# A change to a kernel

A Trainium2 kernel in raw Bass. Each change is traced through the code before it is run; then its result is given, and at the end why.

## The inputs

From the reference program:

~~~python
kernel_name = 'mk_adaln_ffn_d2_seqx_r8_23f270'
~~~

The reference program's inputs, by name, type and shape:

~~~text
x: float32 [2, 512, 128]
cond_1024: float32 [2, 128]
mask_Bx1x1xS_ff0: float32 [2, 1, 1, 512]
L0_cond_c_attn_w: float32 [128, 384]
L0_cond_c_attn_b: float32 [384]
L0_cond_c_proj_w: float32 [128, 128]
L0_cond_c_proj_b: float32 [128]
L0_cond_uk_w: float32 [128, 128]
L0_cond_uk_b: float32 [128]
L0_cond_uv_w: float32 [128, 128]
L0_cond_uv_b: float32 [128]
L0_ffn_expert_tokens: float32 [8, 128]
L0_ffn_W1: float32 [8, 128, 512]
L0_ffn_b1: float32 [8, 512]
L0_ffn_W2: float32 [8, 512, 512]
L0_ffn_b2: float32 [8, 512]
L0_ffn_W3: float32 [8, 512, 128]
L0_ffn_b3: float32 [8, 128]
L1_cond_weight: float32 [1, 128, 128, 1]
L1_ffn_gate_w: float32 [128, 8]
L1_ffn_c_fc: float32 [8, 128, 512]
L1_ffn_fc_bias: float32 [8, 1, 512]
L1_ffn_c_proj: float32 [8, 512, 128]
L1_ffn_proj_bias: float32 [8, 1, 128]
~~~

## The kernel

This version passes the check below. Parts that the changes do not touch are left out, as marked.

~~~python
from contextlib import ExitStack
import concourse.bass as bass
from concourse import mybir
ALU = mybir.AluOpType
ACT = mybir.ActivationFunctionType
F32 = mybir.dt.float32
BF16 = mybir.dt.bfloat16
F16 = mybir.dt.float16
I32 = mybir.dt.int32
U32 = mybir.dt.uint32
AX_X = mybir.AxisListType.X
P = 128
B, S, D = 2, 512, 128
R = S // P
H, HD = 16, 8
G = 4
NG = H // G
KC = S // P
E = 8
HID = 512
HC = HID // P
# ... lines 22 to 30 left out
IMG = 32
LEAD = 7
GATHERED = 3
SLOTS0 = B * S
NB = (2 * B * S + E * (P - 1) + LEAD) // P
CAP = int(1.25 * B * S * 2 / E)
CT = -(-CAP // P)
LAST = CAP - (CT - 1) * P
# ... lines 39 to 41 left out
IN_UP = 16.0
W_UP = 128.0
DOWN = 1.0 / (IN_UP * W_UP)
PRODUCTS = ((0, 0), (0, 1), (1, 0))
W_TILES = HC * HC + 2 * HC
PAIRS = E // 2
# ... lines 48 to 55 stand in the diff
    3 * E * HC + 5, 3 * E * HC + 5 + E)
N_ROWS = ROW_IMG + B
# ... lines 58 to 63 left out
UNITS = score_units()
# ... lines 65 to 68 left out
def build(nc, x, cond, mask, attn_w, attn_b, proj_w, proj_b, uk_w, uk_b, uv_w, uv_b,
          et, W1, b1, W2, b2, W3, b3, l1w, gate_w, c_fc, fc_b, c_proj, pr_b, out):
    ctx = ExitStack()
    with ctx:
        def dram(name, shape, dt):
            return nc.dram_tensor(name, shape, dt).ap()
        def sem(name):
            return ctx.enter_context(nc.semaphore(name))
        q_rows_d = [dram(f"q_rows{b}", (ROWS, H, S), BF16) for b in range(B)]
# ... lines 78 to 86 stand in the diff
            early = sb("early", [P, 4, H, 32], F32, pre)
            hsel, place, onec, vplace = (early[:, n] for n in range(4))
            k32 = sb("k32", [P, B, IMG + S], F32, pre)
            xT = sb("xT", [P, B, S], F32, pre)
            q32 = sb("q32", [P, B, S], F32, pre)
# ... lines 92 to 103 left out
        zeros = w2_sb[HC - 1][1][:, 2 * 2 * HID:]
        w1_all = [sb(f"w1_sb{q}", [P, E * HID], F16) for q in range(2)]
        w1_sb = [[w1_all[q][:, m * E * P:(m + 1) * E * P] for q in range(2)] for m in range(HC)]
        w_ring = [sb(f"w_ring{n}", [P, E * P]) for n in range(W_RING)]
        x_sb = sb("x_sb", [P, B, R, D])
        sent = sb("sent", [P, B, 2, R, D + 1])
        ident = sb("ident", [P, P])
# ... lines 111 to 118 left out
        iota_e = sb("iota_e", [P, R, E])
        base0 = sb("base0", [P, E])
# ... lines 121 to 131 stand in the diff
        oh = sb("oh", [P, 2, B, R, E])
        ohsum = sb("ohsum", [P, B, R, E])
        cnt = sb("cnt", [P, 2, B, E])
        cntb = sb("cntb", [P, 2, B, E], BF16)
        rank = sb("rank", [P, 2, B, R, E])
# ... lines 137 to 145 stand in the diff
        sel = sb("sel", [P, B, R, E])
        slot_no = sb("slot_no", [P, CAP], F16)
# ... lines 148 to 187 left out
        prb_sb = sb("prb_sb", [P, E, D])
        back = sb("back", [P, 2, B, R, D])
        early0 = back[:, :, :, :, :].rearrange("p k b r d -> p (k b r d)").bitcast(F16)
        onehot0 = early0[:, 0:GATHERED * B * R * P].rearrange("p (i q n) -> p i q n", i=GATHERED, q=B * R)
        xg_lead = early0[:, GATHERED * B * R * P:GATHERED * (B * R * P + 2 * D + 2)].rearrange(
# ... lines 193 to 199 stand in the diff
            xgT = sb("xgT", [P, 2, 2, P], F16, f0)
            h32 = sb("h32", [P, 2, HID], F32, f0)
            z32 = sb("z32", [P, HID], F32, f0)
# ... lines 203 to 220 stand in the diff
        (x_in, rows_in, wqkv_in, uk_in, cond_in, mask_in, misc_in, b3_in, w_hi, w_lo, l1w_in,
         zero_out, zero0_out) = sems(
            "x_in rows_in wqkv_in uk_in cond_in mask_in misc_in b3_in w_hi w_lo l1w_in "
            "zero_out zero0_out")
        w_in = [sem(f"w_in{n}") for n in range(W_RING)]
        pool_step, dve_step, act_step, ident_ready, consts, zeroed = sems(
            "pool_step dve_step act_step ident_ready consts zeroed")
        (xT_done, xT_ready, cols_done, cols_ready, img_done, qkv_done, qkv_ready, hi_ready,
         mid_ready, parts_ready, v_done, v_ready, simg_done, simg_ready, vimg_done, vimg_ready,
         var_ready, sqrt_ready, wc_ready, wcT_done, wcT_ready, mask_ready, kbd_ready, vplace_ready) = sems(
# ... lines 231 to 233 left out
        rows_out = [sem(f"rows_out{n}") for n in range(2 * B)]
        fill_ready, filled, trimmed, masked, wqk_ready, own_ready = sems(
            "fill_ready filled trimmed masked wqk_ready own_ready")
        a_done, a_used, m_parts, s_done, exp_done, cut_ready, pv_done, o_ready, cnt_ready, slot_ready, tab_ready = sems(
            "a_done a_used m_parts s_done exp_done cut_ready pv_done o_ready cnt_ready slot_ready tab_ready")
        qk_in = [sem(f"qk_in{n}") for n in range(SLOTS)]
        max_in = [sem(f"max_in{n}") for n in range(SLOTS)]
        sent0, tx_done, xgT_ready, mm1_done, gelu1_done, h1_ready, mm2_done, gelu2_done, h2_ready, \
            mm3_done, y_ready = sems(
                "sent0 tx_done xgT_ready mm1_done gelu1_done h1_ready mm2_done gelu2_done h2_ready "
                "mm3_done y_ready")
        hi1_ready, hi2_ready, z_copied, tz_done = sems("hi1_ready hi2_ready z_copied tz_done")
        xg_in = [sem(f"xg_in{n}") for n in range(2)]
# ... lines 247 to 263 stand in the diff
            def step(ins):
                nonlocal steps
                steps += 1
                ins.then_inc(stepped, 1)
                eng.wait_ge(stepped, steps)
# ... lines 269 to 292 left out
        def merged(one, two):
            at = sorted([(i / len(one), 0, p) for i, p in enumerate(one)]
# ... lines 295 to 298 left out
        for n in range(groups + LAG):
            first = a_pieces(n) if n < groups + 1 else []
            if n == groups:
                first = first + tail(0)
# ... lines 303 to 308 left out
        def bank(n):
            return pair[n // 2][:, n % 2, :] if n < 4 else single[n - 4][:, :]
        FC_BANKS = (2, 3, 6, 7)
        XC_BANKS = ((0, 1), (4, 5))
# ... lines 313 to 323 left out
        def table(eng, row, first, n):
            _, values = nc.values_load_multi_w_load_instructions(
# ... lines 326 to 346 left out
        def _(sp):
# ... lines 348 to 368 left out
            def store_parts(b):
                for i in range(2):
                    n = 2 * b + i
                    rows = (k_rows_d if i else q_rows_d)[b].rearrange("(c d) h t -> (d h) c t", d=HD)
                    width = IMG + S if i else S
# ... lines 374 to 423 left out
            def load_block(i, first):
                s = i % 2
                sp.wait_ge(xgT_ready, i - 1)
                sp.dma_start(xg[:, s], x0_d[bass.ds(first, P), :]
                             ).then_inc(xg_in[s], 16)
            def collect(src, signals):
                by_token = src[1:FREE1].rearrange("(k b p r) d -> k b p r d", k=2, b=B, r=R)
                for b in range(B):
                    for k in range(2):
                        sp.dma_start(back[:, k, b], by_token[k, b]).then_inc(signals[b], 16)
            sp.wait_ge(a_done, a_at[("on", B - 1, R - 1)] + 1)
            sp.dma_start(b3_sb[:, :], b3.rearrange("e d -> (e d)").partition_broadcast(P)).then_inc(b3_in, 16)
            sp.wait_ge(a_used, len(a_order))
            sp.wait_ge(sent0, 16 * B * R * 2)
            for i in range(GATHERED, GATHERED + 2):
                load_block(i, i * SLOTS0)
            for i in range(GATHERED):
                sp.dma_start(xg_lead[:, i, :], x0_d[i * SLOTS0:i * SLOTS0 + P, :]).then_inc(lead_in, 16)
            for i in range(GATHERED + 2, LEAD):
                load_block(i, i * SLOTS0)
            sp.wait_ge(tab_ready, 1)
            for i in range(LEAD, NB):
                load_block(i, *table(mybir.EngineType.SP, 1, i, 1))
# ... lines 447 to 467 stand in the diff
                sp.dma_start(out[b].rearrange("(p r) d -> p r d", r=R), x_sb[:, b]).then_inc(out_sent, 16)
            sp.wait_ge(out_sent, 16 * B)
        @block.gpsimd
        def _(pool):
# ... lines 472 to 477 left out
            pool.affine_select(out=ident[:, :], in_=ident[:, :], compare_op=ALU.not_equal, fill=1.0, base=0,
                               pattern=[[-1, P]], channel_multiplier=1).then_inc(ident_ready, 1)
            for t, v in ((identb, 0.0), (identh, 0.0), (causal_a, 0.0), (tri, 1.0),
                         (onesb, 1.0), (hmask, 1.0)):
                last = pool.memset(t[:, :], v)
            pool.memset(zero_row[:, :], 0.0)
            step(pool.memset(early[:, 0:3], 0.0))
            pool.affine_select(out=identb[:, :], in_=identb[:, :], compare_op=ALU.not_equal, fill=1.0,
                               base=0, pattern=[[-1, P]], channel_multiplier=1)
            pool.affine_select(out=identh[:, :], in_=identh[:, :], compare_op=ALU.not_equal, fill=1.0,
                               base=0, pattern=[[-1, P]], channel_multiplier=1)
            pool.affine_select(out=causal_a[:, :], in_=causal_a[:, :], compare_op=ALU.is_ge, fill=MASKED,
                               base=0, pattern=[[-1, P]], channel_multiplier=1)
            pool.affine_select(out=tri[:, :], in_=tri[:, :], compare_op=ALU.is_ge, fill=0.0, base=-1,
                               pattern=[[1, P]], channel_multiplier=-1)
            step(pool.affine_select(out=hmask[:, :], in_=hmask[:, :], compare_op=ALU.is_ge, fill=0.0,
                                    base=0, pattern=[[-HD, H]], channel_multiplier=1))
            step(pool.affine_select(out=hmask[:, :], in_=hmask[:, :], compare_op=ALU.is_ge, fill=0.0,
                                    base=HD - 1, pattern=[[HD, H]], channel_multiplier=-1))
# ... lines 497 to 502 left out
            any_f = {"allow_small_or_imprecise_dtypes": True}
            pool.iota(slot_no[:, :], [[1, CAP]], base=1, channel_multiplier=0, **any_f)
            pool.iota(iota_e[:, :, :], [[0, R], [1, E]], base=0, channel_multiplier=0, **any_f)
            pool.iota(base0[:, :], [[SLOTS0, E]], base=0, channel_multiplier=0, **any_f)
            step(pool.iota(tcut[:, :, :], [[0, E], [P, SLOTS0 // P]], base=0, channel_multiplier=0, **any_f))
            pool.memset(tcut[:, 0:LEAD, 0], float(2 * B * S))
# ... lines 509 to 518 stand in the diff
            step(pool.tensor_copy(mpart[:, 1, :], mres[:, :]))
            pool.tensor_tensor(mpart[:, 2, :], mres[:, :], mpart[:, 1, :], ALU.subtract).then_inc(mask_ready, 1)
# ... lines 521 to 533 left out
            def cut(n, k):
                v, w = s_index(n, k), p_index(n, k)
                kc, heads, _ = UNITS[k - 1]
                width = S - kc * P
                probs = p_ring[:, w % P_RING, 0:heads * width].rearrange("p (h t) -> p h t", h=heads)[:, :, 0:P]
                pool.wait_ge(exp_done, v + 1)
                pool.affine_select(out=probs, in_=probs, compare_op=ALU.is_ge, fill=0.0, base=0,
                                   pattern=[[0, heads], [1, P]], channel_multiplier=-1).then_inc(cut_ready, 1)
            for piece in schedule:
                if piece[0] != "s" or piece[2] == 0:
                    continue
                _, n, k = piece
                for tile in range(W_RING, W3_FIRST):
                    if load_at[tile - W_RING] == s_index(n, k):
                        load_weights(tile)
                        if tile < W_RING + N_CLEAR0:
                            pool.dma_start(x0_clear[tile - W_RING], zeros[:, 0:run].rearrange("p (o c) -> p o c", o=1)
                                           .broadcast_to([P, x0_clear.shape[2], run])).then_inc(zero0_out, 16)
                cut(n, k)
            def dispatch(b, k, slots, dst, signal):
                for r in range(R):
                    row = sent[:, b, k, r, :]
                    pool.indirect_dma_start(
                        dst, bass.IndirectOffsetOnAxis(ap=slots[:, k, b, r:r + 1], axis=0),
                        row.bitcast(F16) if dst is x0_d else row, None).then_inc(signal, 16)
            for n in range(W3_FIRST, LAST_PAIR):
                load_weights(n)
            pool.wait_ge(zero_out, 16 * N_CLEAR)
# ... lines 562 to 572 left out
            for i in range(NB):
                if i + LAST_PAIR + 2 < W_TILES:
                    load_weights(i + LAST_PAIR + 2)
                if LEAD <= i < LEAD + E // 2:
                    two = slice(2 * (i - LEAD), 2 * (i - LEAD) + 2)
# ... lines 578 to 583 stand in the diff
                                   ).then_inc(l1w_in, 16)
                if i:
# ... lines 586 to 588 left out
                pool.wait_ge(y_ready, i + 1)
                ids = id_now[:, i % 2:i % 2 + 1] if i >= GATHERED - 1 else xg_lead[:, i, 2 * D:].bitcast(I32)
# ... lines 591 to 613 stand in the diff
            act.dma_start(uk_sb, uk_w).then_inc(uk_in, 16)
            act.dma_start(uv_sb, uv_w).then_inc(uk_in, 16)
            act.wait_ge(fill_ready, 1)
            for t, col in ((qr, 1), (kr, 2)):
                flat = t[:, :, :, :].rearrange("p s j t -> p (s j t)").bitcast(F32)
                act.activation(flat, fill[:, 0:1].broadcast_to([P, flat.shape[1]]), ACT.Identity,
                               bias=fill[:, col:col + 1]).then_inc(filled, 1)
                if col == 1:
                    act.wait_ge(wqkv_in, 16)
                    act.copy(wqk[:, :, :].rearrange("p i (d h) -> p i d h", h=H),
                             wqkv[:, 0:2 * D].rearrange("p (i h d) -> p i d h", i=2, d=HD)).then_inc(wqk_ready, 1)
                    act.wait_ge(rows_in, 16 * 9)
# ... lines 626 to 639 stand in the diff
                src = k32[:, b, :] if i else q32[:, b, :]
                act.wait_ge(qkv_ready, n + 1)
                act.copy(part[:, n, 0, 0:w], src).then_inc(hi_ready, 1)
                act.wait_ge(mid_ready, n + 1)
                act.copy(part[:, n, 1, 0:w], res[:, i, 0:w]).then_inc(act_step, 1)
            act.wait_ge(var_ready, 1)
            act.activation(nrm[:, :, 2], nrm[:, :, 1], ACT.Sqrt).then_inc(sqrt_ready, 1)
            def high_part(n):
                act.wait_ge(w_in[n % W_RING], 16 * (n // W_RING + 1))
                act.activation(w_tile(n)[1][0], w_ring[n % W_RING][:, :], ACT.Copy, scale=W_UP).then_inc(w_hi, 1)
# ... lines 650 to 652 left out
            for piece in schedule:
                if piece[0] != "s":
                    continue
                _, n, k = piece
# ... lines 657 to 669 left out
                kc, heads, _ = UNITS[k - 1]
                width = heads * (S - kc * P)
# ... lines 672 to 710 left out
            for e in range(E):
                act.activation(fc16[0][:, e], fc_sb[:, e], ACT.Copy, scale=W_UP)
                act.activation(cp16[0][:, e], cp_sb[:, e].rearrange("p c d -> p (c d)"), ACT.Copy, scale=W_UP
                               ).then_inc(fc_hi, 1)
            for b in range(B):
# ... lines 716 to 734 stand in the diff
                        act.wait_ge(hT_ready, 2 * e - 1 + c // 2)
                    act.activation(h1_32[:, c, :], bank(FC_BANKS[c])[:, 0:CAP], ACT.Gelu,
                                   bias=cols[:, ROW_FC + e * HC + c:ROW_FC + e * HC + c + 1], scale=DOWN
                                   ).then_inc(hid_done, 1)
                    if c % 2:
                        act.wait_ge(hid_done, e * HC + c + 1)
                        if e >= 2:
                            act.wait_ge(z_done, e - 1)
                        act.activation(hT[:, e % 2, 0, c - 1:c + 1, :], h1_32[:, c - 1:c + 1, :], ACT.Copy,
                                       scale=IN_UP).then_inc(hT_hi, 1)
            act.wait_ge(p_ready, 1)
            for b in range(B):
                act.wait_ge(back1_in[b], 32)
                for r in range(R):
                    ins = act.activation(back[:, 1, b, r, :], back[:, 1, b, r, :], ACT.Copy,
                                         scale=p_sb[:, 1, b, r:r + 1])
                ins.then_inc(weighted, 1)
        @block.tensor
        def _(pe):
            mm, tr = pe.matmul, pe.transpose
# ... lines 755 to 810 left out
            def score(n, t, hp):
# ... lines 812 to 816 left out
                for i in range(2):
                    j = 2 * hp + i
                    to = a_bank(("score", n, t, hp))[:, i, :]
# ... lines 820 to 997 left out
            def logits(b):
                pe.wait_ge(xcT_ready, b + 1)
# ... lines 1000 to 1002 left out
                ins.then_inc(lg_done, 1)
            for b in range(B):
                for r in range(R):
                    pe.wait_ge(x1_ready, b * R + r + 1)
                    ins = mm(bank(XC_BANKS[b][1])[:, r * D:(r + 1) * D], x_sb[:, b, r, :], wcT_sb[:, b, :],
                             start=True, stop=True)
                ins.then_inc(xcT_done, 1)
                for r in range(R):
                    ins = mm(bank(XC_BANKS[b][0])[:, r * D:(r + 1) * D], wcT_sb[:, b, :], x_sb[:, b, r, :],
                             start=True, stop=True)
                ins.then_inc(xc_done, 1)
                logits(b)
            c1 = cntb[:, :, :, :].rearrange("p k b e -> p (k b) e")
# ... lines 1016 to 1027 stand in the diff
                    if e:
                        pe.wait_ge(bank_read, e)
                    for q in range(B * R):
                        pe.wait_ge(onehot_ready, e * B * R + q + 1)
                        b, r = divmod(q, R)
# ... lines 1033 to 1044 stand in the diff
                pe.wait_ge(tgT_ready, e + 1)
                for c in range(HC):
                    n = e * HC + c
                    if e:
                        pe.wait_ge(hid_done, n - HC + 1)
                    for i, (wq, xq) in enumerate(PRODUCTS):
                        ins = mm(bank(FC_BANKS[c])[:, 0:CAP], fc16[wq][:, e, c * P:(c + 1) * P],
                                 tgT[:, e % 2, xq, :], start=(i == 0), stop=(i == len(PRODUCTS) - 1))
                    ins.then_inc(fc_done, 1)
            def project(e):
# ... lines 1055 to 1082 stand in the diff
            tt, ts, copy = dve.tensor_tensor, dve.tensor_scalar, dve.tensor_copy
            dve.memset(zeros[:, :], 0.0).then_inc(zeroed, 1)
# ... lines 1085 to 1094 left out
            copy(uvT, bank(2)[:, 2 * P:3 * P]).then_inc(cols_ready, 1)
# ... lines 1096 to 1407 left out
            def split_weights(e):
                dve.wait_ge(fc_hi, e + 1)
                for raw, (hi, lo) in ((fc_sb[:, e], fc16), (cp_sb[:, e].rearrange("p c d -> p (c d)"), cp16)):
                    ins = dve.scalar_tensor_tensor(out=lo[:, e], in0=raw, scalar=W_UP, in1=hi[:, e],
                                                   op0=ALU.mult, op1=ALU.subtract)
                ins.then_inc(fc_lo, 1)
# ... lines 1414 to 1416 left out
            for b in range(B):
                dve.wait_ge(back_in[b], 32)
                step(tt(back[:, 0, b], back[:, 0, b], back[:, 1, b], ALU.add))
                for r in range(R):
# ... lines 1421 to 1429 stand in the diff
                choose(b)
# ... lines 1431 to 1468 stand in the diff
                for q in range(B * R):
                    b, r = divmod(q, R)
                    ts(onehot[e % 2][:, q, :], slot_no[:, :], sel[:, b, r, e:e + 1], None, ALU.is_equal
                       ).then_inc(onehot_ready, 1)
            def copy_low(e):
                dve.wait_ge(early_done, 2 * e + 2)
                dve.wait_ge(tgT_hi, e + 1)
# ... lines 1476 to 1490 stand in the diff
                                         ).then_inc(tgT_ready, 1)
            def split_h(e):
                for half in range(2):
                    mine = slice(2 * half, 2 * half + 2)
                    dve.wait_ge(hT_hi, 2 * e + half + 1)
                    dve.scalar_tensor_tensor(out=hT[:, e % 2, 1, mine, :], in0=h1_32[:, mine, :], scalar=IN_UP,
                                             in1=hT[:, e % 2, 0, mine, :], op0=ALU.mult, op1=ALU.subtract
# ... lines 1498 to 1513 stand in the diff
            for b in range(B):
                dve.wait_ge(xc_hi, b + 1)
                dve.scalar_tensor_tensor(out=xc16[1][:, b].rearrange("p (r d) -> p r d", d=D),
# ... lines 1517 to 1551 stand in the diff
                for r in range(R):
                    ins = dve.scalar_tensor_tensor(out=x_sb[:, b, r, :], in0=back[:, 0, b, r, :],
                                                   scalar=p_sb[:, 0, b, r:r + 1], in1=x_sb[:, b, r, :],
                                                   op0=ALU.mult, op1=ALU.add)
                step(ins)
                dve.wait_ge(weighted, b + 1)
                tt(x_sb[:, b], x_sb[:, b], back[:, 1, b], ALU.add).then_inc(r_ready, 1)
# ... lines 1559 to 1575 left out
    for i, (shape, dtype) in enumerate(_OUTS):
# ... lines 1577 to 1581 left out
~~~

## The check

Each version is built for the chip and then run in the instruction-level simulator with its race detector on. The run must end, and the outputs must be finite and agree with the reference within bounds. A version can fail by a data race, a semaphore race, a deadlock, NaN or inf, wrong values, a read of memory that it has not written, or a refusal by the build. The simulator fills memory that was never written with NaN and refuses most reads of bytes that still belong to an earlier tile. The race detector takes semaphore waits and drains, with what follows from them, as order. Queue order serves between TensorE's matmuls and transposes, except in the row-tile case below; on another engine it does not order a compute instruction's write after an earlier compute instruction's read, whatever the distance. It also counts as data races, when nothing orders them, two engines on one PSUM bank and 32-partition quadrant, reads included; two matmuls from different row tiles of one tiling mode into one bank and quadrant; and two Pool instructions in which different Q7 cores both read or both write the same 16 partitions, the cores being counted from each operand's start partition. A wait on an engine's compute instruction covers its earlier compute instructions. Most reads of SBUF or PSUM bytes last written under another tensor's name are refused, padding included.

## Change 1, to the kernel above

~~~diff
--- before.py
+++ after.py
@@ -48,8 +48,11 @@
 W3_FIRST = HC + (PAIRS - 1) * HC
 LAST_PAIR = W3_FIRST + HC
 W_RING = 4
-DUMP1 = E * CAP
-EARLY = 3
+CHUNKS = E * CAP // P
+PER_PAIR = CHUNKS // PAIRS
+assert CHUNKS * P == E * CAP and PER_PAIR * PAIRS == CHUNKS and E * CAP % (2 * P) == 0
+DROPPED = 4 * CHUNKS * P
+EARLY = 4
 PREPARED = 5
 ROW_B1, ROW_B2, ROW_FC, ROW_QK, ROW_UK, ROW_PROJ, ROW_UV, ROW_ET, ROW_IMG = (
     0, E * HC, 2 * E * HC, 3 * E * HC, 3 * E * HC + 2, 3 * E * HC + 3, 3 * E * HC + 4,
@@ -78,9 +81,9 @@
         k_rows_d = [dram(f"k_rows{b}", (ROWS, H, IMG + S), BF16) for b in range(B)]
         FREE1 = 1 + 2 * B * S
         x0_d = dram("x0_slots", (E * SLOTS0, 2 * D + 2), F16)
-        x1_d = dram("x1_slots", (DUMP1 + 2 * B * S, D + 1), F32)
+        xc_d = dram("xc_rows", (1 + B * S, D), F32)
         y0_d = dram("y0_rows", (FREE1, D), F32)
-        y1_d = dram("y1_rows", (FREE1 + E * CT * P, D), F32)
+        y1_d = dram("y1_rows", (FREE1 + CHUNKS * P, D), F32)
         def sb(name, shape, dt=F32, stack=ctx):
             return stack.enter_context(nc.sbuf_tensor(name, shape, dt))
         with ExitStack() as pre:
@@ -121,11 +124,7 @@
         tcut = sb("tcut", [1, E, SLOTS0 // P])
         bidx = sb("bidx", [1, NB, E])
         warm = sb("warm", [P, 2])
-        dump = sb("dump", [P, 2 * B * R])
-        rank_d = sb("rank_d", [P, 2, B, R])
         lg = sb("lg", [P, B, R, E])
-        free_row = sb("free_row", [P, E, CT])
-        is_free = sb("is_free", [P, CT])
         top_v = sb("top_v", [P, B, R, 8])
         top_i = sb("top_i", [P, B, R, 8], U32)
         top_f = sb("top_f", [P, B, R, 8])
@@ -137,9 +136,7 @@
         pick = sb("pick", [P, 2, B, R, E])
         slot_f = sb("slot_f", [P, 2, B, R])
         rank_f = sb("rank_f", [P, 2, B, R])
-        keep = sb("keep", [P, 2, B, R])
         slot0 = sb("slot0", [P, 2, B, R], I32)
-        slot1 = sb("slot1", [P, 2, B, R], I32)
         p_sb = sb("p_sb", [P, 2, B, R])
         dl = sb("dl", [P, B, R])
         th = sb("th", [P, B, R])
@@ -193,7 +190,17 @@
             "p (i n) -> p i n", i=GATHERED)
         id_all = sb("id_all", [P, NB], I32)
         id_now = sb("id_now", [P, 2], I32)
-        id1 = sb("id1", [P, E, CT], I32)
+        token_id = sb("token_id", [P, 2, B, R])
+        chunk_no = sb("chunk_no", [P, CHUNKS])
+        free_row = sb("free_row", [P, CHUNKS])
+        is_free = sb("is_free", [P, CHUNKS])
+        is_second = sb("is_second", [P, CHUNKS])
+        id1 = sb("id1", [P, CHUNKS], I32)
+        row1 = sb("row1", [P, CHUNKS], I32)
+        lost = sb("lost", [P, 2, B, R])
+        slot1 = sb("slot1", [P, 2, B, R], I32)
+        at_chunk = sb("at_chunk", [P, 2, 2 * B * R], I32)
+        at_chunk_f = sb("at_chunk_f", [P, 2, 2 * B * R])
         xcT = sb("xcT", [P, B, R, P])
         with ExitStack() as f0:
             xg = sb("xg", [P, 2, 2 * D + 2], F16, f0)
@@ -203,18 +210,25 @@
             h1 = sb("h1", [P, 2, 2, HID], F16, f0)
             h2 = sb("h2", [P, 2, 2, HID], F16, f0)
             y_sb = sb("y_sb", [P, 2, D], F32, f0)
-        tg = sb("tg", [P, 2, CT, D + 1])
+        tg = sb("tg", [P, (E - EARLY) // 2, PER_PAIR, D])
         tgT = sb("tgT", [P, 2, 2, CAP], F16)
         hT = sb("hT", [P, 2, 2, HC, CAP], F16)
-        z_sb = [sb(f"z_sb{n}", [P, CT, D]) for n in range(2)]
-        z_sb += [w1_sb[n][1].bitcast(F32)[:, 0:CT * D].rearrange("p (c d) -> p c d", c=CT) for n in range(2)]
+        z_sb = [w1_all[n // 3][:, :].bitcast(F32)[:, n % 3 * PER_PAIR * D:(n % 3 + 1) * PER_PAIR * D]
+                .rearrange("p (c d) -> p c d", c=PER_PAIR) for n in range(PAIRS)]
+        within16 = w_ring[0][:, :].bitcast(F16)[:, 0:2 * B * R * P].rearrange("p (n w) -> p n w", w=P)
+        chunk16 = w_ring[1][:, :].bitcast(F16)[:, 0:2 * B * R * CHUNKS].rearrange("p (n c) -> p n c", c=CHUNKS)
+        def own_chunks(e):
+            first = 0 if e % 2 == 0 else CAP // P
+            last = CT - 1 if e % 2 == 0 else 0
+            return [(first + t, 0, P, t * P) if e % 2 == 0 else (first + t, 0, P, t * P - (P - LAST))
+                    for t in range(CT) if t != last] + [
+                    (first + last, 0 if e % 2 == 0 else P - LAST, LAST if e % 2 == 0 else P,
+                     last * P)]
         fc16, cp16 = ([t[:, :].rearrange("p (e n) -> p e n", e=E) for t in w2_sb[k]] for k in range(2))
         onehot = [t[:, 0:B * R * CAP].rearrange("p (q n) -> p q n", q=B * R)
                   for t in (w2_sb[2][1], w2_sb[3][1])]
         xc16 = [w2_sb[3][0][:, q * B * R * D:(q + 1) * B * R * D].rearrange("p (b n) -> p b n", b=B)
                 for q in range(2)]
-        tg_early = [w1_sb[e][0].bitcast(F32)[:, 0:CT * (D + 1)].rearrange("p (c d) -> p c d", c=CT)
-                    for e in range(EARLY)]
         h1_32 = w2_sb[2][0][:, :].bitcast(F32)[:, 0:HC * CAP].rearrange("p (c n) -> p c n", c=HC)
         def sems(names):
             return [sem(n) for n in names.split()]
@@ -247,17 +261,17 @@
         lead_in, marked, id_copied = sems("lead_in marked id_copied")
         y_out = [sem(f"y_out{n}") for n in range(2)]
         back_in = [sem(f"back_in{n}") for n in range(B)]
-        x1_ready, xc_done, xc_ready, xcT_done, xcT_ready, lg_done, cnt1_ready, rank1_done, slot1_ready, dl_ready, \
-            th_ready, sent1 = sems(
-                "x1_ready xc_done xc_ready xcT_done xcT_ready lg_done cnt1_ready rank1_done slot1_ready dl_ready "
-                "th_ready sent1")
+        x1_ready, xc_done, xc_ready, xcT_done, xcT_ready, lg_done, cnt1_ready, rank1_done, dl_ready, th_ready, \
+            xc_out, split_slots, id_done, id1_ready, row1_ready = sems(
+                "x1_ready xc_done xc_ready xcT_done xcT_ready lg_done cnt1_ready rank1_done dl_ready th_ready "
+                "xc_out split_slots id_done id1_ready row1_ready")
         fc_hi, fc_lo, hid_done, hT_hi = sems("fc_hi fc_lo hid_done hT_hi")
-        xc_hi, xc_lo, onehot_ready, early_done, tgT_hi, early_in, id_ready, p_ready, weighted = sems(
-            "xc_hi xc_lo onehot_ready early_done tgT_hi early_in id_ready p_ready weighted")
+        xc_hi, xc_lo, onehot_ready, early_done, tgT_hi, p_ready, weighted = sems(
+            "xc_hi xc_lo onehot_ready early_done tgT_hi p_ready weighted")
         tt_done, tgT_ready, fc_done, hT_ready, z_done, z_ready, r_ready, out_sent = sems(
             "tt_done tgT_ready fc_done hT_ready z_done z_ready r_ready out_sent")
-        tg_in = [sem(f"tg_in{n}") for n in range(2)]
-        z_out = [sem(f"z_out{n}") for n in range(4)]
+        tg_in = [sem(f"tg_in{n}") for n in range(E - EARLY)]
+        z_out = sem("z_out")
         back1_in = [sem(f"back1_in{n}") for n in range(B)]
         def stepper(eng, stepped):
             steps = 0
@@ -447,21 +461,11 @@
             for s in range(2):
                 sp.wait_ge(y_out[s], 16 * ((NB - s + 1) // 2))
             collect(y0_d, back_in)
-            def load_expert(e, to, signal):
-                if e >= EARLY + 2:
-                    sp.wait_ge(tgT_ready, e - 1)
-                whole = e * CAP + (CT - 1) * P
-                sp.dma_start(to[:, 0:CT - 1], x1_d[e * CAP:whole, :]
-                             .rearrange("(c p) d -> p c d", p=P)).then_inc(signal, 16)
-                sp.dma_start(to[0:LAST, CT - 1], x1_d[whole:whole + LAST, :]).then_inc(signal, 16)
-            sp.wait_ge(sent1, 16 * B * R * 2)
-            for e in (EARLY, EARLY + 1, *range(EARLY), *range(EARLY + 2, E)):
-                if e < EARLY:
-                    load_expert(e, tg_early[e], early_in)
-                else:
-                    load_expert(e, tg[:, e % 2], tg_in[e % 2])
-            for s in range(4):
-                sp.wait_ge(z_out[s], 16 * CT * (E // 4))
+            for b in range(B):
+                sp.wait_ge(xc_ready, b + 1)
+                sp.dma_start(xc_d[1 + b * S:1 + (b + 1) * S].rearrange("(p r) d -> p r d", r=R),
+                             sent[:, b, 0, :, 0:D]).then_inc(xc_out, 16)
+            sp.wait_ge(z_out, 16 * CHUNKS)
             collect(y1_d, back1_in)
             for b in range(B):
                 sp.wait_ge(r_ready, b + 1)
@@ -509,10 +513,9 @@
             pool.iota(bidx[:, :, :], [[1, NB], [0, E]], base=-LEAD, channel_multiplier=0, **any_f)
             for b in range(B):
                 for k in range(2):
-                    pool.iota(sent[:, b, k].bitcast(I32)[:, :, D], [[1, R]], base=1 + (k * B + b) * S,
-                              channel_multiplier=R)
-            pool.iota(free_row[:, :, :], [[CT * P, E], [P, CT]], base=FREE1, channel_multiplier=1, **any_f)
-            pool.iota(dump[:, :], [[P, 2 * B * R]], base=DUMP1, channel_multiplier=1, **any_f).then_inc(consts, 1)
+                    last = pool.iota(sent[:, b, k].bitcast(I32)[:, :, D], [[1, R]], base=1 + (k * B + b) * S,
+                                     channel_multiplier=R)
+            last.then_inc(consts, 1)
             pool.wait_ge(mask_in, 16)
             step(pool.tensor_copy(mpart[:, 0, :], mask_sb[:, :]))
             step(pool.tensor_tensor(mres[:, :], mask_sb[:, :], mpart[:, 0, :], ALU.subtract))
@@ -578,6 +581,12 @@
                     pool.dma_start(fc_sb[:, two, :], c_fc[two].rearrange("e p n -> p e n")).then_inc(l1w_in, 16)
                     pool.dma_start(cp_sb[:, two], c_proj[two].rearrange("e (c p) n -> p e c n", p=P)
                                    ).then_inc(l1w_in, 16)
+                if i == LEAD + E // 2 + 1:
+                    pool.iota(token_id[:, :, :, :], [[B * S, 2], [S, B], [1, R]], base=1, channel_multiplier=R,
+                              **any_f)
+                    pool.iota(chunk_no[:, :], [[1, CHUNKS]], base=0, channel_multiplier=0, **any_f)
+                    pool.iota(free_row[:, :], [[P, CHUNKS]], base=FREE1, channel_multiplier=1, **any_f
+                              ).then_inc(consts, 1)
                 if i == LEAD + E // 2:
                     pool.dma_start(prb_sb[:, :, :].rearrange("p e d -> p (e d)"),
                                    pr_b.rearrange("e o d -> (e o d)").partition_broadcast(P)
@@ -591,23 +600,33 @@
                 pool.indirect_dma_start(
                     y0_d, bass.IndirectOffsetOnAxis(ap=ids, axis=0),
                     y_sb[:, i % 2, :], None).then_inc(y_out[i % 2], 16)
-            for n in range(2 * B):
-                k, b = divmod(n, B)
-                if n < 2:
-                    pool.wait_ge(xc_ready, 2 * (n + 1))
-                    pool.wait_ge(slot1_ready, n + 1)
-                else:
-                    pool.wait_ge(sent1, 16 * R * n)
-                dispatch(b, k, slot1, x1_d, sent1)
-            for e in range(E):
+            def gather_rows(e):
+                pool.wait_ge(xc_out, 16 * B)
+                pool.wait_ge(row1_ready, 1)
+                first = 0 if e % 2 == 0 else CT
+                for c in range(first, CT if e % 2 == 0 else PER_PAIR):
+                    j = e // 2 * PER_PAIR + c
+                    pool.indirect_dma_start(
+                        tg[:, (e - EARLY) // 2, c, :], None, xc_d,
+                        bass.IndirectOffsetOnAxis(ap=row1[:, j:j + 1], axis=0)).then_inc(tg_in[e - EARLY], 16)
+            def scatter_rows(e):
+                pool.wait_ge(id1_ready, 1)
                 pool.wait_ge(z_ready, e + 1)
-                if e < EARLY:
-                    pool.wait_ge(id_ready, e + 1)
-                for c in range(CT):
-                    k = P if c < CT - 1 else LAST
+                first = 0 if e % 2 == 0 else CT - 1
+                for c in range(first, CT - 1 if e % 2 == 0 else PER_PAIR):
+                    j = e // 2 * PER_PAIR + c
                     pool.indirect_dma_start(
-                        y1_d, bass.IndirectOffsetOnAxis(ap=id1[0:k, e, c:c + 1], axis=0),
-                        z_sb[e % 4][0:k, c, :], None).then_inc(z_out[e % 4], 16)
+                        y1_d, bass.IndirectOffsetOnAxis(ap=id1[:, j:j + 1], axis=0),
+                        z_sb[e // 2][:, c, :], None).then_inc(z_out, 16)
+            gather_rows(EARLY)
+            pool.wait_ge(tg_in[0], 16 * CT)
+            gather_rows(EARLY + 1)
+            scatter_rows(0)
+            for e in range(EARLY + 2, E):
+                gather_rows(e)
+                scatter_rows(e - EARLY - 1)
+            for e in range(E - EARLY - 1, E):
+                scatter_rows(e)
         @block.scalar
         def _(act):
             act.dma_start(wqkv[:, :], attn_w).then_inc(wqkv_in, 16)
@@ -626,14 +645,13 @@
                     own = slice(ROW_QK, ROW_UK + 1)
                     act.copy(rows_own[own, :].rearrange("p (d h) -> p d h", h=H), by_dim(rows_sb[own, :])
                              ).then_inc(own_ready, 1)
-            x1_clear = x1_d[0:DUMP1].rearrange("(p n w) d -> p n (w d)", p=P, n=4)
             y1_clear = y1_d[1:FREE1].rearrange("(p n w) d -> p n (w d)", p=P, n=2)
             act.wait_ge(zeroed, 1)
             act.wait_ge(x_in, 16)
-            for target in (x1_clear, y1_clear):
-                _, runs, width = target.shape
-                act.dma_start(target, zeros[:, 0:2 * width].bitcast(F32).rearrange("p (o c) -> p o c", o=1)
-                              .broadcast_to([P, runs, width])).then_inc(zero_out, 16)
+            _, runs, width = y1_clear.shape
+            act.dma_start(y1_clear, zeros[:, 0:2 * width].bitcast(F32).rearrange("p (o c) -> p o c", o=1)
+                          .broadcast_to([P, runs, width])).then_inc(zero_out, 16)
+            act.dma_start(xc_d[0:1], zeros[0:1, 0:2 * D].bitcast(F32)).then_inc(zero_out, 16)
             for n in range(2 * B):
                 b, i = divmod(n, 2)
                 w = IMG + S if i else S
@@ -716,19 +734,20 @@
                 act.wait_ge(xcT_done, b + 1)
                 act.copy(xcT[:, b].rearrange("p r n -> p (r n)"), bank(XC_BANKS[b][1])).then_inc(xcT_ready, 1)
                 act.wait_ge(xc_done, b + 1)
-                for k in range(2):
-                    act.copy(sent[:, b, k, :, 0:D],
-                             bank(XC_BANKS[b][0]).rearrange("p (r d) -> p r d", d=D)
-                             ).then_inc(xc_ready, 1)
+                act.copy(sent[:, b, 0, :, 0:D], bank(XC_BANKS[b][0]).rearrange("p (r d) -> p r d", d=D)
+                         ).then_inc(xc_ready, 1)
                 act.activation(xc16[0][:, b], bank(XC_BANKS[b][0]), ACT.Copy, scale=IN_UP).then_inc(xc_hi, 1)
-            for e in range(EARLY):
+            act.wait_ge(dl_ready, 1)
+            act.activation(th[:, :, :], dl[:, :, :], ACT.Tanh, scale=0.5).then_inc(th_ready, 1)
+            def copy_high(e):
                 act.wait_ge(early_done, 2 * e + 1)
                 if e >= 2:
                     act.wait_ge(fc_done, (e - 1) * HC)
                 act.copy(tgT[:, e % 2, 0, :], bank(0)[:, 0:CAP]).then_inc(tgT_hi, 1)
-            act.wait_ge(dl_ready, 1)
-            act.activation(th[:, :, :], dl[:, :, :], ACT.Tanh, scale=0.5).then_inc(th_ready, 1)
+            copy_high(0)
             for e in range(E):
+                if e + 1 < EARLY:
+                    copy_high(e + 1)
                 for c in range(HC):
                     act.wait_ge(fc_done, e * HC + c + 1)
                     if e and c % 2 == 0:
@@ -1016,12 +1035,11 @@
             for n in range(2 * B):
                 if n < 2:
                     pe.wait_ge(cnt1_ready, n + 1)
-                to = bank(6 if n == 0 else 7)[:, n * E:(n + 1) * E]
+                to = bank(7)[:, n * E:(n + 1) * E]
                 ins = mm(to, tri[:, :], c1[:, n, :], start=True, stop=(n == 0))
                 for before in range(n):
                     ins = mm(to, onesb[:, :], c1[:, before, :], start=False, stop=(before == n - 1))
-                if n in (0, 2 * B - 1):
-                    ins.then_inc(rank1_done, 1)
+            ins.then_inc(rank1_done, 1)
             def gather(e):
                 for part, (parts_made, bank_read) in enumerate(((xc_hi, tgT_hi), (xc_lo, tgT_ready))):
                     pe.wait_ge(parts_made, B)
@@ -1033,12 +1051,20 @@
                         ins = mm(bank(part)[:, 0:CAP], xc16[part][:, b, r * D:(r + 1) * D], onehot[e % 2][:, q, :],
                                  start=(q == 0), stop=(q == B * R - 1))
                     ins.then_inc(early_done, 1)
+            def chunk_ids():
+                pe.wait_ge(split_slots, 2)
+                for n in range(2 * B * R):
+                    ins = mm(bank(5)[:, 0:CHUNKS], within16[:, n, :], chunk16[:, n, :], start=(n == 0),
+                             stop=(n == 2 * B * R - 1))
+                ins.then_inc(id_done, 1)
             def transpose_t(e):
-                pe.wait_ge(tg_in[e % 2], 32 * ((e - EARLY) // 2 + 1))
-                pe.wait_ge(tgT_ready, max(e - 1, EARLY))
-                for c in range(CT):
-                    k = P if c < CT - 1 else LAST
-                    ins = tr(bank(e % 2)[:, c * P:c * P + k], tg[0:k, e % 2, c, 0:D], ident[0:k, 0:k])
+                pe.wait_ge(tg_in[e - EARLY], 16 * (CT if e % 2 == 0 else PER_PAIR - CT))
+                if e % 2:
+                    pe.wait_ge(tg_in[e - 1 - EARLY], 16 * CT)
+                pe.wait_ge(tgT_ready, e - 1)
+                for c, at, end, to in own_chunks(e):
+                    ins = tr(bank(e % 2)[:, to:to + end - at], tg[at:end, (e - EARLY) // 2, c, :],
+                             ident[at:end, at:end])
                 ins.then_inc(tt_done, 1)
             def hidden(e):
                 pe.wait_ge(fc_lo, e + 1)
@@ -1055,28 +1081,29 @@
                 pe.wait_ge(hT_ready, (e + 1) * 2)
                 if e >= 2:
                     pe.wait_ge(z_ready, e - 1)
-                for t in range(CT):
-                    k = P if t < CT - 1 else LAST
+                for t, (_, at, end, to) in enumerate(own_chunks(e)):
                     for c in range(HC):
                         for i, (wq, hq) in enumerate(PRODUCTS):
-                            ins = mm(bank(4 + e % 2)[0:k, t * P:t * P + D],
-                                     hT[:, e % 2, hq, c, t * P:t * P + k], cp16[wq][:, e, c * D:(c + 1) * D],
-                                     start=(c == 0 and i == 0), stop=(c == HC - 1 and i == len(PRODUCTS) - 1))
+                            ins = mm(bank(4 + e % 2)[at:end, t * D:(t + 1) * D],
+                                     hT[:, e % 2, hq, c, to:to + end - at], cp16[wq][:, e, c * D:(c + 1) * D],
+                                     start=(c == 0 and i == 0), stop=(c == HC - 1 and i == len(PRODUCTS) - 1),
+                                     tile_position=(0, at))
                 ins.then_inc(z_done, 1)
-            gather(0)
-            for e in range(EARLY):
-                if e + 1 < EARLY:
-                    gather(e + 1)
+            def prepare(e):
+                if e < EARLY:
+                    gather(e)
+                else:
+                    transpose_t(e)
+            prepare(0)
+            for e in range(E):
+                if e + 1 < E:
+                    prepare(e + 1)
                 hidden(e)
-                if e:
+                if e == 0:
+                    chunk_ids()
+                else:
                     project(e - 1)
-            transpose_t(EARLY)
-            for e in range(EARLY - 1, E):
-                if e + 2 < E:
-                    transpose_t(e + 2)
-                if e + 1 < E:
-                    hidden(e + 1)
-                project(e)
+            project(E - 1)
         @block.vector
         def _(dve):
             step = stepper(dve, dve_step)
@@ -1421,9 +1448,6 @@
                     dve.scalar_tensor_tensor(out=x_sb[:, b, r, :], in0=back[:, 0, b, r, :], scalar=0.5,
                                              in1=x_sb[:, b, r, :], op0=ALU.mult, op1=ALU.add
                                              ).then_inc(x1_ready, 1)
-            dve.memset(tg[:, :, CT - 1, :], 0.0)
-            for e in range(EARLY):
-                dve.memset(tg_early[e][:, CT - 1, :], 0.0)
             def choices(b):
                 dve.wait_ge(lg_done, b + 1)
                 step(copy(lg[:, b].rearrange("p r e -> p (r e)"), bank(2 + b)[:, 0:R * E]))
@@ -1431,38 +1455,53 @@
                 step(dve.tensor_reduce(cnt[:, :, b, :], oh[:, :, b].rearrange("p k r e -> p k e r"), AX_X,
                                        ALU.add))
                 copy(cntb[:, :, b, :], cnt[:, :, b, :]).then_inc(cnt1_ready, 1)
-            def slots(first, last, got):
-                n = last - first
+            def ranks():
                 sets = "p k b r e -> p (k b) r e"
-                rank_s = rank[:, :, :, :, :].rearrange(sets)[:, first:last]
-                oh_s = oh[:, :, :, :, :].rearrange(sets)[:, first:last]
-                step(copy(rank_s[:, :, 0, :], got.rearrange("p (q e) -> p q e", e=E)))
+                rank_s = rank[:, :, :, :, :].rearrange(sets)
+                oh_s = oh[:, :, :, :, :].rearrange(sets)
+                dve.wait_ge(rank1_done, 1)
+                step(copy(rank_s[:, :, 0, :], bank(7)[:, 0:2 * B * E].rearrange("p (q e) -> p q e", e=E)))
                 for r in range(1, R):
                     step(tt(rank_s[:, :, r, :], rank_s[:, :, r - 1, :], oh_s[:, :, r - 1, :], ALU.add))
-                flat4 = lambda t: t.rearrange("p q r e -> p (q r) e")
-                flat3 = lambda t: t[:, :, :, :].rearrange("p k b r -> p (k b r)")[:, first * R:last * R]
-                pick_f = flat4(pick[:, :, :, :, :].rearrange(sets)[:, first:last])
-                step(tt(pick_f, flat4(oh_s), flat4(rank_s), ALU.mult))
-                step(dve.tensor_reduce(flat3(rank_f), pick_f, AX_X, ALU.add))
-                mine = dump[:, first * R:last * R]
-                ts(flat3(keep), flat3(rank_f), float(CAP), None, ALU.is_lt)
-                step(tt(flat3(rank_d), flat3(rank_f), mine, ALU.subtract))
-                for q in range(first, last):
-                    ins = dve.scalar_tensor_tensor(out=slot_f[:, q // B, q % B, :], in0=top_f[:, q % B, :, q // B],
-                                                   scalar=float(CAP), in1=rank_d[:, q // B, q % B, :],
-                                                   op0=ALU.mult, op1=ALU.add)
-                step(ins)
-                step(tt(flat3(slot_f), flat3(slot_f), flat3(keep), ALU.mult))
-                tt(flat3(slot1), flat3(slot_f), mine, ALU.add).then_inc(slot1_ready, 1)
+                step(tt(pick[:, :, :, :, :].rearrange("p k b r e -> p (k b r) e"),
+                        oh[:, :, :, :, :].rearrange("p k b r e -> p (k b r) e"),
+                        rank[:, :, :, :, :].rearrange("p k b r e -> p (k b r) e"), ALU.mult))
             choices(0)
-            dve.wait_ge(rank1_done, 1)
-            slots(0, 1, bank(6)[:, 0:E])
             choices(1)
-            dve.wait_ge(rank1_done, 2)
-            slots(1, 2 * B, bank(7)[:, E:2 * B * E])
+            ranks()
             tt(ohsum[:, :, :, :], oh[:, 0], oh[:, 1], ALU.add)
             step(tt(sel[:, :, :, :], pick[:, 0], pick[:, 1], ALU.add))
             step(tt(sel[:, :, :, :], sel[:, :, :, :], ohsum[:, :, :, :], ALU.add))
+            def split_slot_numbers():
+                flat = lambda t: t[:, :, :, :].rearrange("p k b r -> p (k b r)")
+                step(dve.tensor_reduce(flat(rank_f), pick[:, :, :, :, :].rearrange("p k b r e -> p (k b r) e"),
+                                       AX_X, ALU.add))
+                ts(flat(lost), flat(rank_f), float(CAP), float(DROPPED), ALU.is_ge, ALU.mult)
+                for k in range(2):
+                    ins = dve.scalar_tensor_tensor(out=slot_f[:, k], in0=top_f[:, :, :, k], scalar=float(CAP),
+                                                   in1=rank_f[:, k], op0=ALU.mult, op1=ALU.add)
+                step(ins)
+                step(tt(flat(slot1), flat(slot_f), flat(lost), ALU.add))
+                ts(at_chunk[:, 0, :], flat(slot1), P - 1, None, ALU.bitwise_and)
+                step(ts(at_chunk[:, 1, :], flat(slot1), P.bit_length() - 1, None, ALU.arith_shift_right))
+                step(ts(at_chunk_f[:, 0, :], at_chunk[:, 0, :], 1.0, None, ALU.add))
+                copy(at_chunk_f[:, 1, :], at_chunk[:, 1, :])
+                for n in range(2 * B * R):
+                    ins = ts(within16[:, n, :], slot_no[:, 0:P], at_chunk_f[:, 0, n:n + 1], None, ALU.is_equal)
+                ins.then_inc(split_slots, 1)
+                wide = [P, 2 * B * R, CHUNKS]
+                step(tt(chunk16, chunk_no[:, :].rearrange("p (o c) -> p o c", o=1).broadcast_to(wide),
+                        at_chunk_f[:, 1, :].rearrange("p (n o) -> p n o", o=1).broadcast_to(wide), ALU.is_equal))
+                tt(chunk16, chunk16, flat(token_id).rearrange("p (n o) -> p n o", o=1).broadcast_to(wide),
+                   ALU.mult).then_inc(split_slots, 1)
+            def row_numbers():
+                dve.wait_ge(id_done, 1)
+                ids = bank(5)[:, 0:CHUNKS]
+                ts(is_second[:, :], ids, float(B * S), float(-B * S), ALU.is_gt, ALU.mult)
+                step(ts(is_free[:, :], ids, 0.0, None, ALU.is_equal))
+                tt(row1[:, :], is_second[:, :], ids, ALU.add).then_inc(row1_ready, 1)
+                step(tt(is_free[:, :], is_free[:, :], free_row[:, :], ALU.mult))
+                tt(id1[:, :], is_free[:, :], ids, ALU.add).then_inc(id1_ready, 1)
             def mark(e):
                 if e >= 2:
                     dve.wait_ge(early_done, 2 * (e - 1))
@@ -1476,15 +1515,10 @@
                 if e >= 2:
                     dve.wait_ge(fc_done, (e - 1) * HC)
                 copy(tgT[:, e % 2, 1, :], bank(1)[:, 0:CAP]).then_inc(tgT_ready, 1)
-            def result_rows(e, ids):
-                step(ts(is_free[:, :], ids, 0.0, None, ALU.is_equal))
-                step(tt(is_free[:, :], is_free[:, :], free_row[:, e, :], ALU.mult))
-                return tt(id1[:, e, :], is_free[:, :], ids, ALU.add)
             def copy_t(e):
                 dve.wait_ge(tt_done, e - EARLY + 1)
                 if e >= 2:
                     dve.wait_ge(fc_done, (e - 1) * HC)
-                result_rows(e, tg[:, e % 2].bitcast(I32)[:, :, D])
                 step(ts(tgT[:, e % 2, 0, :], bank(e % 2)[:, 0:CAP], IN_UP, None, ALU.mult))
                 dve.scalar_tensor_tensor(out=tgT[:, e % 2, 1, :], in0=bank(e % 2)[:, 0:CAP], scalar=IN_UP,
                                          in1=tgT[:, e % 2, 0, :], op0=ALU.mult, op1=ALU.subtract
@@ -1498,16 +1532,16 @@
                                              ).then_inc(hT_ready, 1)
             def add_bias(e):
                 dve.wait_ge(z_done, e + 1)
-                if e >= 4:
-                    dve.wait_ge(z_out[e % 4], 16 * CT * (e // 4))
                 got = bank(4 + e % 2)
-                dve.scalar_tensor_tensor(out=z_sb[e % 4][:, 0:CT - 1, :],
+                whole = own_chunks(e)[0][0]
+                c, at, end, _ = own_chunks(e)[-1]
+                dve.scalar_tensor_tensor(out=z_sb[e // 2][:, whole:whole + CT - 1, :],
                                          in0=got[:, 0:(CT - 1) * D].rearrange("p (c d) -> p c d", d=D),
                                          scalar=DOWN, in1=prb_sb[:, e:e + 1, :].broadcast_to([P, CT - 1, D]),
                                          op0=ALU.mult, op1=ALU.add)
-                dve.scalar_tensor_tensor(out=z_sb[e % 4][0:LAST, CT - 1, :],
-                                         in0=got[0:LAST, (CT - 1) * D:CT * D], scalar=DOWN,
-                                         in1=prb_sb[0:LAST, e, :], op0=ALU.mult, op1=ALU.add
+                dve.scalar_tensor_tensor(out=z_sb[e // 2][at:end, c, :],
+                                         in0=got[at:end, (CT - 1) * D:CT * D], scalar=DOWN,
+                                         in1=prb_sb[at:end, e, :], op0=ALU.mult, op1=ALU.add
                                          ).then_inc(z_ready, 1)
             tt(dl[:, :, :], top_v[:, :, :, 0], top_v[:, :, :, 1], ALU.subtract).then_inc(dl_ready, 1)
             mark(0)
@@ -1517,35 +1551,29 @@
                                          in0=sent[:, b, 0, :, 0:D], scalar=IN_UP,
                                          in1=xc16[0][:, b].rearrange("p (r d) -> p r d", d=D),
                                          op0=ALU.mult, op1=ALU.subtract).then_inc(xc_lo, 1)
-            for e in range(EARLY):
+            for e in range(E):
                 if e + 1 < EARLY:
                     mark(e + 1)
-                copy_low(e)
+                if e < EARLY:
+                    copy_low(e)
+                else:
+                    copy_t(e)
+                if e == 0:
+                    dve.wait_ge(consts, 2)
+                    split_slot_numbers()
+                    row_numbers()
+                    dve.wait_ge(th_ready, 1)
+                    ts(p_sb[:, 0], th[:, :, :], 0.5, 0.5, ALU.mult, ALU.add)
+                    ts(p_sb[:, 1], th[:, :, :], -0.5, 0.5, ALU.mult, ALU.add).then_inc(p_ready, 1)
                 if PREPARED + e < E:
                     split_weights(PREPARED + e)
                 if e:
                     split_h(e - 1)
-                    if e >= 2:
-                        add_bias(e - 2)
-            dve.wait_ge(th_ready, 1)
-            ts(p_sb[:, 0], th[:, :, :], 0.5, 0.5, ALU.mult, ALU.add)
-            ts(p_sb[:, 1], th[:, :, :], -0.5, 0.5, ALU.mult, ALU.add).then_inc(p_ready, 1)
-            for e in range(PREPARED + EARLY, E):
-                split_weights(e)
-            add_bias(EARLY - 2)
-            split_h(EARLY - 1)
-            copy_t(EARLY)
-            for e in range(EARLY - 1, E):
-                if e + 2 < E:
-                    copy_t(e + 2)
-                if e == EARLY - 1:
-                    dve.wait_ge(early_in, 32 * EARLY)
-                    for n in range(EARLY):
-                        result_rows(n, tg_early[n].bitcast(I32)[:, :, D]).then_inc(id_ready, 1)
-                        dve.wait_ge(id_ready, n + 1)
-                if e + 1 < E:
-                    split_h(e + 1)
-                add_bias(e)
+                if e >= 2:
+                    add_bias(e - 2)
+            split_h(E - 1)
+            add_bias(E - 2)
+            add_bias(E - 1)
             dve.wait_ge(p_ready, 1)
             for b in range(B):
                 dve.wait_ge(back1_in[b], 32)
~~~

### Trace

1. Hunks in order.
   - Constants: `CHUNKS`, `PER_PAIR`, `DROPPED`, and `EARLY` 3 to 4.
   - DRAM: `x1_d` replaced by `xc_d`; `y1_d` has `CHUNKS * P` free rows.
   - Tiles: `dump`, `rank_d`, `keep` go; `token_id`, `chunk_no`, `row1`, `lost`, `at_chunk`, `at_chunk_f` come; `tg` loses its id column; `z_sb` lies in `w1_all`, `within16` and `chunk16` in `w_ring`; `tg_early` goes.
   - Semaphores: `xc_out`, `split_slots`, `id_done`, `id1_ready`, `row1_ready`; one `tg_in` per late expert; one `z_out`.
   - SP stores xc rows. Pool gathers and scatters whole chunks. ACT clears `xc_d[0:1]`, writes `sent` once and interleaves `copy_high`.
   - PE: ranks in bank 7, `chunk_ids` in bank 5, new `transpose_t` wait, `project` by `own_chunks`, one loop over `prepare`.
   - DVE: `ranks`, `split_slot_numbers`, `row_numbers`, `add_bias`, one loop over experts.

2. Numbers. CAP = 320, CT = 3, LAST = 64, CHUNKS = 20, PER_PAIR = 5. `own_chunks` of an even expert gives (0,0,128,0), (1,0,128,128), (2,0,64,256); of an odd one (3,0,128,64), (4,0,128,192), (2,64,128,0). Each covers columns 0 to 319 once, and the halves of chunk 2 do not overlap.

3. Aliases. `w1_all` holds 2048 fp32 per partition, and three `z_sb` pieces of 640 take 1920, so they fit. `w_ring[0]` holds 2048 fp16 and `within16` takes 16 × 128 = 2048 exactly; `chunk16` takes 320. Token ids reach 1 + 1024 + 512 + 511 = 2048, which fp16 holds exactly. A dropped slot has at least 10240 added, so its chunk is at least 80 and equals no `chunk_no` up to 19.

4. Do the clears and constants still count? Two targets still raise `zero_out`, now `y1_clear` and `xc_d[0:1]`. `consts` gets its second increment at block 12, and NB = 3071 // 128 = 23, so that trip exists and `dve.wait_ge(consts, 2)` can be met. Row 0 of `xc_d` serves empty slots, and `id - 1024` for second choices lands on the stored rows 1 to 1024.

5. Ranks now share bank 7. Each `start=True` clears the bank's bits, but each group n finishes before the next starts, so the earlier sums keep their data. DVE reads only after the single `rank1_done`. That closes.

6. Bank 5 holds ids after `hidden(0)`. Could `project(1)` overwrite them? It waits `hT_ready` 4, which `split_h(1)` gives on DVE after `row_numbers`; a wait on that engine covers its earlier reads. Closed by `pe.wait_ge(hT_ready, (e + 1) * 2)`.

7. Banks 0 and 1 with EARLY = 4. `gather(e)` puts the high product in bank 0 for every early expert, and ACT reads it: `act.copy(tgT[:, e % 2, 0, :], bank(0)[:, 0:CAP]).then_inc(tgT_hi, 1)`. Late experts write `bank(e % 2)`, so `transpose_t(4)` writes bank 0. Is `copy_high(3)` finished by then?
   - The old line was `pe.wait_ge(tgT_ready, max(e - 1, EARLY))`: with EARLY = 3 the first late expert waited for 3, all early experts. The new line is `pe.wait_ge(tgT_ready, e - 1)`, which for e = 4 is again 3, covering experts 0, 1 and 2 only.
   - `copy_low(3)`, which waits `tgT_hi` 4, gives `tgT_ready` its fourth increment. That fourth increment would cover ACT's read; the third does not.

8. Do PE's other waits before `transpose_t(4)` cover it? PE's order is `gather(3)` at loop e = 2, `hidden(2)`, `project(1)`, then at e = 3 `prepare(4)` before `hidden(3)`.
   - `gather(3)` part 0 waits `tgT_hi` 3, part 1 `tgT_ready` 3, and `onehot_ready` for mark 3; none follows `copy_high(3)`.
   - `hidden(2)` waits `tgT_ready` 3, `fc_lo` 3 and `hid_done` up to 2·4 + 3 − 4 + 1 = 8, the activations of experts 0 and 1. ACT does `copy_high(3)` at its loop e = 2, after these.
   - `project(1)` waits `hT_ready` 4. DVE gives that in its loop e = 2, after `copy_low(2)` and before `copy_low(3)`; it rests on `hT_hi` 4 from ACT's loop e = 1.
   - `tg_in[0]` at 48 comes from Pool gathers that rest on `xc_out` and `row1_ready`, both signalled before `copy_high(3)`.
   So no chain leads from ACT's read of bank 0 for expert 3 to PE's write of bank 0 for expert 4.

9. Is there contact? The copy takes bank 0, columns 0 to 319, on all partitions; the transposes write the same columns. `copy_high(3)` waits `early_done` 7 and `fc_done` 8, so it may run while PE is at `hidden(2)` or later. The Trainium skill's PSUM page says a TensorE write and a ScalarE read of one bank and quadrant with nothing between them is a collision, and that hardware does not arbitrate. If the transposes land first, expert 3's rows are also lost.

10. Bank 1 next: `transpose_t(5)` waits `tgT_ready` 4, which `copy_low(3)` itself gives, so it closes. `transpose_t(6)` waits 5, given after `copy_t(4)` read bank 0.

11. A second place: in `split_slot_numbers`, `copy(at_chunk_f[:, 1, :], at_chunk[:, 1, :])` follows a `step`. Then come sixteen `within16` writes, and `tt(chunk16, ...)` reads `at_chunk_f[:, 1, :]`. The last `within16` raises `split_slots`, but DVE does not wait on it, so no semaphore orders this read after its write. The skill's VectorE page says the pipeline drain is no visibility fence, though one intervening op removed the stale read on the chip. Whether distance satisfies the detector is less sure than step 8.

12. Remaining. Partial transposes from partition 64 go to bank 1 and those from partition 0 to bank 0, so two 64-row tiles do not meet in one bank. `z_sb` chunk 2 is scattered only after the odd expert's `z_ready`. No wait cycle appears: Tanh needs only `dl_ready`, given before `mark(0)`.

13. Weighing: the missing fourth `tgT_ready` before `transpose_t(4)` leaves a PE write and an ACT read of bank 0 unordered on every schedule, whatever the timing. The DVE read in step 11 points to the same kind. The forecast is a data race, reported before any value is compared.

Verdict before the run: it fails with a data race (chance of passing: 5 in 100).

### Result

The version failed with a data race.

~~~text
RaceCondition: Single-core race (core 0)
READ(at_chunk_f) without proper synchronization with prior op WRITE(at_chunk_f) which is DVE instruction #605, but this READ is only synchronized with DVE instructions through #604.
Prior Instruction I-8114 : DVE TensorCopy wait:S[dve_step]>=120 out=[dt.float32@at_chunk_f_set+16:[[32, 128], [1, 16]]] in=[dt.int32@at_chunk_set+16:[[32, 128], [1, 16]]] 
Current Instruction I-8131 : DVE TensorTensor out=[dt.float16@w_ring1_set:[[2048, 128], [1, 320]]] in=[dt.float32@chunk_no_set:[[20, 128], [0, 16], [1, 20]], dt.float32@at_chunk_f_set+16:[[32, 128], [1, 16], [0, 20]]] op=AluOpType.is_equal  update:S[dve_step]++1
~~~

## Trying a fix

Step 11 found it: the reported write, DVE #605 (I-8114), is the unstepped `copy` into `at_chunk_f[:, 1, :]`, and I-8131 is the first `chunk16` product, synchronized only through #604. Steps 7 and 8 name a second missing order, `transpose_t(4)` on bank 0, mended too.

~~~diff
--- before.py
+++ after.py
@@ -1062,5 +1062,5 @@
                 if e % 2:
                     pe.wait_ge(tg_in[e - 1 - EARLY], 16 * CT)
-                pe.wait_ge(tgT_ready, e - 1)
+                pe.wait_ge(tgT_ready, max(e - 1, EARLY))
                 for c, at, end, to in own_chunks(e):
                     ins = tr(bank(e % 2)[:, to:to + end - at], tg[at:end, (e - EARLY) // 2, c, :],
@@ -1486,5 +1486,5 @@
                 step(ts(at_chunk[:, 1, :], flat(slot1), P.bit_length() - 1, None, ALU.arith_shift_right))
                 step(ts(at_chunk_f[:, 0, :], at_chunk[:, 0, :], 1.0, None, ALU.add))
-                copy(at_chunk_f[:, 1, :], at_chunk[:, 1, :])
+                step(copy(at_chunk_f[:, 1, :], at_chunk[:, 1, :]))
                 for n in range(2 * B * R):
                     ins = ts(within16[:, n, :], slot_no[:, 0:P], at_chunk_f[:, 0, n:n + 1], None, ALU.is_equal)
~~~

The step makes DVE wait for the `at_chunk_f` copy before `chunk16` reads it, and `stepper` keeps its own count. The fourth `tgT_ready` follows `tgT_hi` 4, so ACT has read bank 0 before `transpose_t(4)` writes it. `copy_low(3)` needs `gather(3)` and `fc_done` 8, both earlier on PE, so no cycle forms. The remaining risk is a hidden fault in the partial transposes, the aliases in `w_ring`, or left-out lines. Chance of passing: 76 in 100.

The patched version passed the check.

The run confirms that both edits together pass; no run tested the bank 0 edit alone, and the patched version was not run on a chip. For the check the patch cures the reported fault. "I-8131 is the first `chunk16` product" is wrong: it is the `is_equal` comparison. Given up: one more DVE wait, and `transpose_t(4)` now also waits for `copy_low(3)`, though ACT's `tgT_hi` 4 alone would order bank 0.

## Why change 1 failed

The rule comes from the message and the stated check: on DVE a semaphore wait or a drain orders a read after a write, and queue order does not, even with sixteen instructions between. Nothing protected this pair before the change, which brought `at_chunk_f` in.

For bank 0, the check takes only waits and drains, with what follows from them, as order between ACT's read and PE's write; the old `max(e - 1, EARLY)` supplied it.

The VectorE page measured that one intervening DVE op removes the stale read, and here there are sixteen.

On a chip. Only the checker objects to this; by the code and the pages no harm to the result on a chip follows (not run).

The trace in hindsight. The outcome was reached chiefly through another fault; step 11 held the reported one, but ranked it second.

Step 13 rests the forecast chiefly on bank 0, but the reported pair lies in DVE's trip e = 0, before `transpose_t(4)`. Step 11's "less sure than step 8" is settled: distance does not satisfy the detector.

Steps 7 to 9 hold on recount as to the order: `e - 1` asks `tgT_ready` for only 3 at expert 4, and no wait covers `copy_high(3)`. No message reported that pair, but the patched version orders it by the fourth `tgT_ready`. In step 10, the 4 and 5 stand.

To carry over. When DVE code is split into small steps, check for every write without its own wait that something else orders it before its first reader: a wait on a later DVE instruction, a drain, or a chain of waits through another engine. A `step` placed before the write does not cover that write.
